# A change to a kernel

A Trainium2 kernel in raw Bass. Each change is traced through the code before it is run; then its result is given, and at the end why.

## The inputs

From the reference program:

~~~python
kernel_name = 'mk_gnn_resnorm_d4_gnn_r32_a871b1'
~~~

The reference program's inputs, by name, type and shape:

~~~text
x: float32 [50000, 96]
src: int32 [50000]
dst: int32 [50000]
edge_attr_32: float32 [50000, 32]
edge_attr_4: float32 [50000, 4]
L0_gnn_W0: float32 [2, 96, 96]
L0_gnn_b0: float32 [2, 96]
L0_gnn_W1: float32 [2, 96, 96]
L0_gnn_b1: float32 [2, 96]
L0_gnn_W2: float32 [2, 192, 96]
L0_gnn_b2: float32 [2, 96]
L1_gnn_qW: float32 [96, 96]
L1_gnn_kW: float32 [96, 96]
L1_gnn_vW: float32 [96, 96]
L2_gnn_W_node: float32 [96, 96]
L2_gnn_b_node: float32 [96]
L2_gnn_g_node: float32 [96]
L2_gnn_beta_node: float32 [96]
L2_gnn_W_edge: float32 [4, 96]
L2_gnn_b_edge: float32 [96]
L2_gnn_g_edge: float32 [96]
L2_gnn_beta_edge: float32 [96]
L2_gnn_W_msg: float32 [288, 96]
L2_gnn_b_msg: float32 [96]
L2_gnn_g_msg: float32 [96]
L2_gnn_beta_msg: float32 [96]
L3_gnn_We: float32 [32, 96]
L3_gnn_be: float32 [96]
L3_gnn_W1: float32 [96, 96]
L3_gnn_b1: float32 [96]
L3_gnn_W2: float32 [96, 96]
L3_gnn_b2: float32 [96]
L3_gnn_gamma: float32 [96]
L3_gnn_beta: float32 [96]
~~~

## The kernel

This version passes the check below. Parts that the changes do not touch are left out, as marked.

~~~python
import concourse.bass as bass
from concourse import mybir
from contextlib import ExitStack
F32 = mybir.dt.float32
I32 = mybir.dt.int32
ALU = mybir.AluOpType
ACT = mybir.ActivationFunctionType
AX = mybir.AxisListType
N = 50000
D = 96
W = D + 1
HEADS = 4
DH = D // HEADS
M = D + HEADS
P = 128
TILES = N // P
TAIL = N - TILES * P
GT = 3
GR = 10
LAPS = TILES // (GT * GR)
GROUPS = LAPS * GR
RING = 5
PAIRS = GROUPS // 2
STEP = 8
SLOTS = TILES + 2
DUMP = N
HALF_TABLE = SLOTS * 5 // 8
# ... lines 28 to 30 left out
class Phase(ExitStack):
    count = 0
    def __init__(self, nc):
        super().__init__()
        self.nc = nc
        Phase.count += 1
        self.tag = f"p{Phase.count}_"
        self.sems = []
    def sbuf(self, name, shape, dt):
        return self.enter_context(self.nc.sbuf_tensor(self.tag + name, shape, dt))
    def psum(self, name, shape, dt):
        return self.enter_context(self.nc.psum_tensor(self.tag + name, shape, dt))
    def semaphore(self, name):
# ... lines 44 to 51 left out
class Count:
    def __init__(self, ctx, nc, name, unit=1):
        self.sem = ctx.semaphore(name)
        self.unit = unit
        nc.sync.sem_inc(self.sem, START * unit)
    def done(self, g):
        return (g + (START + 1)) * self.unit
    def free(self, g, ring):
        return (g + (START + 1 - ring)) * self.unit
class DmaRing:
    def __init__(self, ctx, nc, name, dmas=1, pool=False, ring=RING):
        self.ring = ring
        self.sems = [ctx.semaphore(f"{name}{s}") for s in range(ring)]
        self.inc = 16 * dmas
        self.first = 1 if pool else 2
        if not pool:
            for s in self.sems:
                nc.sync.sem_inc(s, self.inc)
    def sem(self, k):
        return self.sems[k % self.ring]
    def done(self, i, k):
        return (i * (GR // self.ring) + (k // self.ring + self.first)) * self.inc
    def free(self, i, k):
        return (i * (GR // self.ring) + (k // self.ring + 1)) * self.inc
def wait_apart(eng, steady, *waits):
    held = [v if isinstance(v, int) else eng.snap(eng.to_reg(v)) for _, v in waits]
    eng.wait_ge(steady, 1)
    for (sem, _), value in zip(waits, held):
        eng.wait_ge(sem, value)
def laps(eng, stages):
    most = max(max(leads) if isinstance(leads, tuple) else leads for leads, _ in stages)
    def group(g):
        return (g // GR, g % GR, *(LAST if g == GROUPS else FULL)) if 0 <= g <= GROUPS else None
    def beside(g):
        for leads, step in stages:
            if isinstance(leads, tuple):
                groups = [group(g + lead) for lead in leads]
                if any(groups):
                    step(*groups)
            elif group(g + leads):
                step(*group(g + leads))
    for g in range(-most, 0):
        beside(g)
    with eng.Fori(0, LAPS - 1) as i:
        for k in range(GR):
            for leads, step in stages:
                if isinstance(leads, tuple):
                    step(*((i + (k + lead) // GR, (k + lead) % GR, *FULL) for lead in leads))
                else:
                    step(i + (k + leads) // GR, (k + leads) % GR, *FULL)
    for g in range(GROUPS - GR, GROUPS + 1):
        beside(g)
def group_rows(dram, g, T, rows):
    if rows == TAIL:
        return dram[TILES * P:N, :].rearrange("(t p) f -> p t f", t=1)
    return dram[bass.ds(g * (GT * P), GT * P), :].rearrange("(t p) f -> p t f", p=P)
def group_cols(dram, g, rows):
    if rows == TAIL:
        return dram[:, TILES * P:N]
    return dram[:, bass.ds(g * (GT * P), GT * P)]
class Chip:
    pass
def gnn(nc, given, out):
    with ExitStack() as ctx:
        def sb(name, shape, dt=F32):
            return ctx.enter_context(nc.sbuf_tensor(name, shape, dt))
        def dram(name, shape, dt=F32):
            return nc.dram_tensor(name, shape, dt, kind="Internal").ap()
        c = Chip()
        c.iota256 = sb("iota256", [P, 2 * P])
        c.tile_base = sb("tile_base", [P, SLOTS])
# ... lines 123 to 129 stand in the diff
        c.w_dst = sb("w_dst", [D, D])
        c.w_feat = sb("w_feat", [D, D])
        c.w_edge4 = sb("w_edge4", [5, D])
        c.w_node = sb("w_node", [D, D])
        c.w_edge32 = sb("w_edge32", [33, D])
        c.w1 = sb("w1", [D, D])
        c.w2 = sb("w2", [W, D])
        c.cols = sb("cols", [D, 10])
        c.stat = sb("stat", [D, GROUPS + 1, 6])
        c.stat_msg = sb("stat_msg", [D, GROUPS + 1, 6])
        c.hop_tab = dram("steps_dram", [(PAIRS + 1), 2 * STEP], I32)
        c.att = [dram(f"att{h}", [P * SLOTS, M]) for h in range(2)]
        x1, x2, x3, x4 = (dram(f"x{l}", [N, D]) for l in range(1, 5))
        x0 = given["x"]
        c.src, c.src_cols, c.dst, c.dst_cols = (given[k] for k in ("src", "src_cols", "dst", "dst_cols"))
        with ExitStack() as early:
# ... lines 146 to 153 left out
            with nc.sbuf_tensor("node_tab", [P, SLOTS, W], F32) as c.node_tab:
                load_and_index(nc, c, given)
                edge_norm(nc, c, given)
                gather_sum(nc, c, x0, clear=c.att)
# ... lines 158 to 162 left out
        with nc.sbuf_tensor("node_tab2", [P, SLOTS, W], F32) as c.node_tab:
# ... lines 164 to 173 left out
def load_and_index(nc, c, given):
    with Phase(nc) as ctx:
        def sb(name, shape, dt=F32):
            return ctx.sbuf(name, shape, dt)
        def sem(name):
            return ctx.semaphore(name)
# ... lines 180 to 186 left out
        step_rows = sb("step_rows", [PAIRS + 1, 2, STEP], I32)
# ... lines 188 to 191 left out
        mix = ctx.psum("mix", [P, 4, 512], F32)
# ... lines 193 to 209 left out
        tail = slice(TILES * P, N)
        src, dst = given["src"], given["dst"]
        @block.sync
        def _(sp):
            sp.wait_ge(filled, 4)
            loads = [(hops[0:PAIRS, :], dst[0:TILES * P].rearrange("(i f) -> i f", i=PAIRS)),
                     (hops[PAIRS:PAIRS + 1, 0:P], dst[N - P:N].rearrange("(o f) -> o f", o=1)),
# ... lines 217 to 227 left out
            sp.dma_start(c.steps[:], c.hop_tab.rearrange("(o i) k -> o (i k)", o=1)).then_inc(steps_in, 16)
            sp.wait_ge(steps_in, 16)
        @block.gpsimd
        def _(pool):
            nc.gpsimd.iota(c.iota256[:], pattern=[[1, 2 * P]], base=0, channel_multiplier=0,
                           allow_small_or_imprecise_dtypes=True)
            nc.gpsimd.iota(c.tile_base[:], pattern=[[P, SLOTS]], base=0, channel_multiplier=0,
# ... lines 235 to 244 left out
            nc.gpsimd.memset(flat(c.node_tab[:, HALF_TABLE:SLOTS, :]), 0.0)
# ... lines 246 to 260 left out
        def _(dve):
# ... lines 262 to 265 left out
            nc.vector.memset(c.zeros[:], 0.0)
# ... lines 267 to 292 left out
            nc.vector.memset(flat(c.node_tab[:, 0:HALF_TABLE, :]), 0.0)
class Norm:
    def __init__(self, ctx, nc, name):
        self.nc = nc
        self.mv = ctx.sbuf(f"{name}_mv", [D, 2], F32)
        self.inv = ctx.sbuf(f"{name}_inv", [D, 1], F32)
        self.root = ctx.sbuf(f"{name}_root", [D, 1], F32)
        self.stepped = ctx.semaphore(f"{name}_stepped")
        self.rooted = ctx.semaphore(f"{name}_rooted")
# ... lines 302 to 318 left out
def flat(ap):
    return ap.rearrange("p a b -> p (a b)")
def record(stat, g):
    return flat(stat[:, bass.ds(g, 1), :])
def edge_norm(nc, c, given):
    with Phase(nc) as ctx:
        def sb(name, shape, dt=F32):
            return ctx.sbuf(name, shape, dt)
        def sem(name):
            return ctx.semaphore(name)
# ... lines 329 to 332 left out
        h_ps = ctx.psum("h_ps", [P, 2, 512], F32)
        fold_ps = ctx.psum("fold_ps", [P, 512], F32)
        norm = Norm(ctx, nc, "edge")
        feats_in = DmaRing(ctx, nc, "feats_in")
# ... lines 337 to 339 left out
        ones_set = sem("ones_set")
# ... lines 341 to 344 left out
        def _(sp):
            def load(i, k, T, rows):
                g = i * GR + k
                wait_apart(nc.sync, ones_set, (multiplied.sem, multiplied.free(g, RING)))
                sp.dma_start(feats[0:4, k % RING, 0:T * rows], group_cols(given["edge4_t"], g, rows))\
                    .then_inc(feats_in.sem(k), 16)
            sp.wait_ge(ones_set, 1)
# ... lines 352 to 375 left out
        def _(dve):
            nc.vector.memset(feats[:], 1.0).then_inc(ones_set, 1)
# ... lines 378 to 383 left out
            dve.wait_ge(counted.sem, counted.done(GROUPS))
            norm.on_vector(dve, c.stat, column(c, "g_edge"), column(c, "beta_edge"), terms)
            dve.wait_ge(shift_set, 1)
            nc.vector.tensor_copy(shift_l[:, D:W], terms[:, 1:2]).then_inc(shift_set, 1)
            dve.wait_ge(folded, 1)
            nc.vector.tensor_copy(c.w_src[:], fold_ps[0:W, 0:D])
            nc.vector.tensor_scalar(c.w_feat[:], c.w_feat[:], terms[:, 0:1], None, ALU.mult)
def clear_table(nc, c):
    with Phase(nc) as ctx:
        block = ctx.enter_context(nc.Block())
        @block.vector
        def _(dve):
            nc.vector.memset(flat(c.node_tab[:, 0:HALF_TABLE, :]), 0.0)
        @block.gpsimd
# ... lines 398 to 408 stand in the diff
        self.added = Count(ctx, nc, "added")
# ... lines 410 to 424 stand in the diff
                nc.tensor.reg_load(more, c.steps[0:1, bass.ds(g * STEP + 4, 4)])
                for j in range(T):
                    count = nc.tensor.snap(more[j], min_val=0, max_val=TILES)
                    with nc.tensor.If(count > 0):
                        with nc.tensor.Fori(0, count):
                            nc.tensor.reg_add(far, far, 1)
                            now = nc.tensor.snap(far)
                            pe.wait_ge(self.far_matched, now)
                            nc.tensor.matmul(self.far_acc[:, 0:W], self.far_hot[0:rows, :], rows_of(k, j, rows),
                                             start=True, stop=True).then_inc(self.far_summed, 1)
                            pe.wait_ge(self.far_added, now)
# ... lines 436 to 447 stand in the diff
        far = nc.vector.alloc_register(self.tag + "far_steps_dve")
        near = [[nc.vector.alloc_register(self.tag + f"near_dve{s}_{j}") for j in range(4)] for s in range(2)]
        more = [nc.vector.alloc_register(self.tag + f"more_dve{j}") for j in range(4)]
        nc.vector.reg_mov(far, 0)
        first = {}
        def match(g, j, rows, base):
            t = g * GT + j
            dve.wait_ge(self.summed.sem, self.summed.free(t, GT))
            nc.vector.tensor_scalar(self.hot[0:rows, j, :], c.iota256[0:rows, :], c.tile_base[0:rows, bass.ds(base, 1)],
                                    c.dst_f[0:rows, bass.ds(t, 1)], ALU.add, ALU.is_equal).then_inc(self.hot_made.sem, 1)
        def add(g, k, j):
            t = g * GT + j
# ... lines 460 to 466 stand in the diff
            nc.vector.reg_load(near[k % 2], c.steps[0:1, bass.ds(g * STEP, 4)])
            match(g, 0, rows, nc.vector.snap(near[k % 2][0], min_val=0, max_val=TILES))
        def middle(i, k, T, rows):
            g = i * GR + k
            regs = near[k % 2]
            for j in range(T):
                first[j] = nc.vector.snap(regs[j], min_val=0, max_val=TILES)
            with nc.vector.If(nc.vector.snap(regs[3], min_val=0, max_val=TILES) > 0):
                nc.vector.reg_load(more, c.steps[0:1, bass.ds(g * STEP + 4, 4)])
                for j in range(T):
                    count = nc.vector.snap(more[j], min_val=0, max_val=TILES)
                    with nc.vector.If(count > 0):
                        with nc.vector.Fori(0, count) as n:
                            nc.vector.reg_add(far, far, 1)
# ... lines 481 to 483 left out
                            dve.wait_ge(self.added.sem, self.added.free(g * GT, 1))
                            nc.vector.tensor_scalar(self.far_hot[0:rows, :], c.iota256[0:rows, 0:P],
                                                    c.tile_base[0:rows, bass.ds(tile, 1)],
                                                    c.dst_f[0:rows, bass.ds(t, 1)], ALU.add, ALU.is_equal)\
                                .then_inc(self.far_matched, 1)
                            dve.wait_ge(self.far_summed, now)
                            at = c.node_tab[:, bass.ds(tile, 1), :]
                            nc.vector.tensor_tensor(at, at, self.far_acc[:, 0:W].rearrange("p (a b) -> p a b", a=1),
                                                    ALU.add).then_inc(self.far_added, 1)
                            dve.wait_ge(self.far_added, now)
            for j in range(1, T):
                match(g, j, rows, first[j])
                add(g, k, j - 1)
        def end(i, k, T, rows):
            add(i * GR + k, k, T - 1)
        return start, middle, end
def gather_sum(nc, c, x, edge32_t=None, clear=()):
    with Phase(nc) as ctx:
        def sb(name, shape, dt=F32):
            return ctx.sbuf(name, shape, dt)
        def sem(name):
            return ctx.semaphore(name)
        rows_in = sb("rows_in", [P, RING, GT, W])
        idx = sb("idx", [P, GR, GT], I32)
# ... lines 508 to 514 stand in the diff
            pre_ps = ctx.psum("pre_ps", [P, 2, 512], F32)
            feats_in = DmaRing(ctx, nc, "feats_in")
            pre_made = Count(ctx, nc, "pre_made")
            msg_made = Count(ctx, nc, "msg_made")
        block = ctx.enter_context(nc.Block())
        @block.sync
        def _(sp):
            def load(i, k, T, rows):
                g = i * GR + k
                if edge32_t is not None:
                    wait_apart(nc.sync, ones_set, (pre_made.sem, pre_made.free(g, GR)))
                else:
                    wait_apart(nc.sync, ones_set, (node_sum.summed.sem,
                                                   node_sum.summed.free(g * GT + GT - 1, GT * GR)))
                sp.dma_start(idx[0:rows, k % GR, 0:T], idx_cols(c.src_cols, c.src, g, rows))\
                    .then_inc(idx_in.sem(k), 16)
            def load_feats(i, k, T, rows):
                g = i * GR + k
                wait_apart(nc.sync, ones_set, (pre_made.sem, pre_made.free(g, RING)))
                sp.dma_start(feats[0:32, k % RING, 0:T * rows], group_cols(edge32_t, g, rows))\
                    .then_inc(feats_in.sem(k), 16)
            sp.wait_ge(ones_set, 1)
            laps(nc.sync, [(0, load)] if edge32_t is None else [(3, load), (0, load_feats)])
        @block.gpsimd
        def _(pool):
            used = pre_made if edge32_t is not None else node_sum.summed
# ... lines 541 to 544 left out
            def gather(i, k, T, rows):
                take.next_group(k, [used_at])
                idx_value, used_value = take.value(idx_at), take.value(used_at)
                pool.wait_ge(ones_set, 1)
# ... lines 549 to 555 left out
        def _(pe):
            pe.wait_ge(ones_set, 1)
            def pre(i, k, T, rows):
                g = i * GR + k
                pe.wait_ge(feats_in.sem(k), feats_in.done(i, k))
                pe.wait_ge(gathered.sem(k), gathered.done(i, k))
                pe.wait_ge(msg_made.sem, msg_made.free(g, 2))
                for j in range(T):
                    to = pre_ps[0:rows, k % 2, j * D:(j + 1) * D]
                    nc.tensor.matmul(to, feats[:, k % RING, j * P:j * P + rows], c.w_edge32[:], start=True, stop=False)
                    last = nc.tensor.matmul(to, c.ident[0:rows, 0:rows], rows_in[0:rows, k % RING, j, 0:D],
                                            start=False, stop=True)
                last.then_inc(pre_made.sem, 1)
            if edge32_t is not None:
                add_up = node_sum.on_tensor(pe, lambda k, j, rows: msg[0:rows, k % 2, j, :],
                                            lambda i, k: pe.wait_ge(msg_made.sem, msg_made.done(i * GR + k)))
            else:
                add_up = node_sum.on_tensor(pe, lambda k, j, rows: rows_in[0:rows, k % RING, j, :],
# ... lines 574 to 588 stand in the diff
                def rectify(i, k, T, rows):
                    g = i * GR + k
                    act.wait_ge(pre_made.sem, pre_made.done(g))
                    act.wait_ge(node_sum.summed.sem, node_sum.summed.free(g * GT + GT - 1, 2 * GT))
                    nc.scalar.activation(msg[0:rows, k % 2, 0:T, 0:D],
                                         pre_ps[0:rows, k % 2, 0:T * D].rearrange("p (a b) -> p a b", a=T),
                                         ACT.Relu).then_inc(msg_made.sem, 1)
                laps(nc.scalar, [(0, rectify)])
        @block.vector
        def _(dve):
            if edge32_t is not None:
                nc.vector.memset(feats[:], 1.0)
                nc.vector.memset(msg[:, :, :, D:W], 1.0)
            nc.vector.memset(rows_in[:, :, :, D:W], 1.0).then_inc(ones_set, 1)
            start, middle, end = node_sum.on_vector(dve)
            laps(nc.vector, [(0, middle), (1, start), (0, end)])
def idx_cols(cols, whole, g, rows):
    if rows == TAIL:
        return whole[TILES * P:N].rearrange("(p o) -> p o", o=1)
    return cols[:, bass.ds(g * GT, GT)]
def gather_tile(nc, to, table, idx):
    return nc.gpsimd.indirect_dma_start(out=to, out_offset=None, in_=table,
                                        in_offset=bass.IndirectOffsetOnAxis(ap=idx, axis=0))
class PoolTakes:
    def __init__(self, nc, tag):
        self.nc, self.tag = nc, tag
        self.rings = []
        self.made = 0
# ... lines 617 to 627 left out
    def value(self, at):
        return self.nc.gpsimd.snap(at[0])
class RowNorm:
    def __init__(self, ctx, nc, c, name, steady, factor=None):
        def sb(what, shape):
            return ctx.sbuf(f"{name}_{what}", shape, F32)
        self.nc, self.c, self.factor, self.steady = nc, c, factor, steady
        self.stat = sb("stat", [P, 2, GT, 6])
        self.mv = sb("mv", [P, 2, GT, 2])
        self.dev = sb("dev", [P, 2, GT])
        self.root = sb("root", [P, 2, GT])
        self.bias = sb("bias", [P, 2, GT])
        self.stat_made = Count(ctx, nc, f"{name}_stat_made")
        self.mv_made = Count(ctx, nc, f"{name}_mv_made")
        self.dev_made = Count(ctx, nc, f"{name}_dev_made")
        self.root_made = Count(ctx, nc, f"{name}_root_made")
        self.bias_made = Count(ctx, nc, f"{name}_bias_made")
    def records(self, g, b, T, rows, tile):
        for j in range(T):
            last = self.nc.vector.bn_stats(self.stat[0:rows, b, j, :], tile(j))
        last.then_inc(self.stat_made.sem, 1)
    def moments(self, g, b, T, rows):
        wait_apart(self.nc.vector, self.steady, (self.stat_made.sem, self.stat_made.done(g)))
        for j in range(T):
            last = self.nc.vector.bn_aggr(self.mv[0:rows, b, j, :], self.stat[0:rows, b, j, :])
        last.then_inc(self.mv_made.sem, 1)
# ... lines 654 to 668 left out
    def apply(self, act, g, b, T, rows, tile, to):
# ... lines 670 to 674 left out
        for j in range(T):
            bias = self.bias[0:rows, b, j:j + 1] if biased else 0.0
            last = self.nc.scalar.activation(to(j), tile(j), ACT.Identity if biased else ACT.Copy, bias=bias,
                                             scale=self.root[0:rows, b, j:j + 1])
        return last
def measure_rows(*parts):
    for norm, g, b, T, rows, tile in parts:
        norm.records(g, b, T, rows, tile)
    for norm, g, b, T, rows, _ in parts:
        norm.moments(g, b, T, rows)
def finish_rows(dve, *parts):
    for norm, g, b, T, rows in parts:
        norm.invert(dve, g, b, T, rows)
    for norm, g, b, T, rows in parts:
        norm.make_bias(dve, g, b, T, rows)
def take_sums(nc, c, steady, taken, used, sums, g, k, T):
    wait_apart(nc.gpsimd, steady, (used.sem, used.free(g, 2)))
    tiles = GT if T == GT else 2
# ... lines 693 to 699 stand in the diff
    return last
def mix_nodes(nc, c, x, x_out, layer, first):
    with Phase(nc) as ctx:
        def sb(name, shape, dt=F32):
            return ctx.sbuf(name, shape, dt)
        x_in = sb("x_in", [P, RING, GT, W])
        sums = sb("sums", [P, 2, GT, W])
        x_t = sb("x_t", [W, 2, GT * P])
        s_t = sb("s_t", [W, 2, GT * P])
        res = sb("res", [P, RING, GT, D])
        x_t_ps = ctx.psum("x_t_ps", [P, 2, 512], F32)
        s_t_ps = ctx.psum("s_t_ps", [P, 2, 512], F32)
        y_ps = ctx.psum("y_ps", [P, 2, 512], F32)
        ones_set = ctx.semaphore("ones_set")
        loaded = DmaRing(ctx, nc, "loaded")
        stored = DmaRing(ctx, nc, "stored")
# ... lines 716 to 722 left out
        spread = RowNorm(ctx, nc, c, "spread", ones_set, factor=D / (D - 1))
        if first is not None:
            first_in = sb("first_in", [P, RING, GT, D])
            z = sb("z", [P, 2, GT, D])
            first_loaded = DmaRing(ctx, nc, "first_loaded")
            z_made = Count(ctx, nc, "z_made")
            norm = RowNorm(ctx, nc, c, "norm", ones_set)
        block = ctx.enter_context(nc.Block())
        @block.sync
        def _(sp):
            def load(i, k, T, rows):
                g = i * GR + k
                wait_apart(nc.sync, ones_set, (x_turned.sem, x_turned.free(g, RING)))
                sp.dma_start(x_in[0:rows, k % RING, 0:T, 0:D], group_rows(x, g, T, rows)).then_inc(loaded.sem(k), 16)
                if first is not None:
                    wait_apart(nc.sync, ones_set, (z_made.sem, z_made.free(g, RING)))
                    sp.dma_start(first_in[0:rows, k % RING, 0:T, :], group_rows(first, g, T, rows))\
                        .then_inc(first_loaded.sem(k), 16)
            sp.wait_ge(ones_set, 1)
# ... lines 742 to 744 left out
        def _(pool):
            def take(i, k, T, rows):
                take_sums(nc, c, ones_set, taken, s_turned, sums, i * GR + k, k, T)
            laps(nc.gpsimd, [(0, take)])
        @block.tensor
        def _(pe):
# ... lines 751 to 760 left out
            def mix(i, k, T, rows):
# ... lines 762 to 766 left out
                for j in range(T):
                    to = y_ps[0:rows, k % 2, j * D:(j + 1) * D]
                    nc.tensor.matmul(to, x_t[:, k % 2, j * P:j * P + rows], c.mix_self[layer][:], start=True, stop=False)
                    last = nc.tensor.matmul(to, s_t[:, k % 2, j * P:j * P + rows], c.mix_near[layer][:],
                                            start=False, stop=True)
                last.then_inc(mixed.sem, 1)
            pe.wait_ge(ones_set, 1)
            laps(nc.tensor, [(1, turn), (0, mix)])
        @block.scalar
        def _(act):
# ... lines 777 to 792 left out
            def store(i, k, T, rows):
                g = i * GR + k
                act.wait_ge(res_made.sem, res_made.done(g))
                nc.scalar.dma_start(group_rows(x_out, g, T, rows), res[0:rows, k % RING, 0:T, :])\
# ... lines 797 to 806 left out
        def _(dve):
# ... lines 808 to 823 left out
            def join(i, k, T, rows):
# ... lines 825 to 828 left out
                for j in range(T):
                    last = nc.vector.scalar_tensor_tensor(z[0:rows, k % 2, j, :], y_ps[0:rows, k % 2, j * D:(j + 1) * D],
                                                          spread.root[0:rows, k % 2, j:j + 1],
                                                          first_in[0:rows, k % RING, j, :], ALU.mult, ALU.add)
                last.then_inc(z_made.sem, 1)
# ... lines 834 to 843 left out
            nc.vector.memset(x_in[:, :, :, D:W], 1.0).then_inc(ones_set, 1)
# ... lines 845 to 848 left out
def attention_edges(nc, c, x):
    with Phase(nc) as ctx:
        def sb(name, shape, dt=F32):
            return ctx.sbuf(name, shape, dt)
        def ps(name):
            return ctx.psum(name, [P, 512], F32)
# ... lines 855 to 864 left out
        pay = sb("pay", [P, 2, GT, M])
        same = sb("same", [P, RING, GT, P])
        before = sb("before", [P, GT, P])
# ... lines 868 to 870 left out
        total = sb("total", [P, RING, GT, M])
# ... lines 872 to 874 left out
        idx_in = DmaRing(ctx, nc, "idx_in", 2, ring=GR)
        sources_in = DmaRing(ctx, nc, "sources_in")
        gathered = DmaRing(ctx, nc, "gathered", 2 * GT, pool=True)
# ... lines 878 to 898 left out
        def _(sp):
# ... lines 900 to 906 left out
            def load_sources(i, k, T, rows):
# ... lines 908 to 910 left out
                row = (c.src[TILES * P:N] if rows == TAIL else c.src[bass.ds(g * (GT * P), GT * P)])
                sp.dma_start(sources[0:rows, k % RING, 0:n], row.rearrange("(o f) -> o f", o=1).to_broadcast([rows, n]))\
# ... lines 913 to 916 left out
        def _(pool):
# ... lines 918 to 921 left out
            added = [nc.gpsimd.alloc_register(f"added{h}") for h in range(2)]
            nc.gpsimd.iota(dump_rows[:], pattern=[[0, 1]], base=DUMP, channel_multiplier=1).then_inc(dump_set, 1)
            pool.wait_ge(dump_set, 1)
            for h in range(2):
                nc.gpsimd.indirect_dma_start(
                    out=c.att[h], out_offset=bass.IndirectOffsetOnAxis(ap=dump_rows[:], axis=0),
                    in_=flat(c.zeros[:])[:, 0:M], in_offset=None, compute_op=ALU.add).then_inc(scattered[h], 16)
                nc.gpsimd.reg_mov(added[h], 16)
# ... lines 930 to 933 left out
            def scatter(j, k, T, rows, total_value):
                h = (GT * k + j) % 2
                added_value = nc.gpsimd.snap(added[h])
# ... lines 937 to 941 left out
                nc.gpsimd.indirect_dma_start(
                    out=c.att[h], out_offset=bass.IndirectOffsetOnAxis(ap=target[0:rows, k % RING, j:j + 1], axis=0),
                    in_=total[0:rows, k % RING, j, :], in_offset=None, compute_op=ALU.add).then_inc(scattered[h], 16)
                nc.gpsimd.reg_add(added[h], added[h], 16)
            def move(of_gather, of_scatter):
                if of_gather:
                    _, k, T, rows = of_gather
                    take.next_group(k, [turned_at])
                    idx_value, turned_value = take.value(idx_at), take.value(turned_at)
                    pool.wait_ge(ready, 1)
                    pool.wait_ge(idx_in.sem(k), idx_value)
                    pool.wait_ge(turned.sem, turned_value)
                    for side in range(2):
                        gather(side, 0, k, T, rows)
                if of_scatter:
                    take.next_group(1, [total_at])
                    total_value = take.value(total_at)
                for j in range(GT):
                    if of_scatter and j < of_scatter[2]:
                        scatter(j, *of_scatter[1:], total_value)
# ... lines 962 to 968 stand in the diff
        def _(pe):
            def turn(i, k, T, rows):
                g = i * GR + k
                pe.wait_ge(gathered.sem(k), gathered.done(i, k))
                pe.wait_ge(s_copied.sem, s_copied.free(g, 1))
                transposed(nc, s_t_ps, T, rows, D, lambda j: rows_s[0:rows, k % RING, j, :], c.ident)
                pe.wait_ge(d_copied.sem, d_copied.free(g, 1))
                transposed(nc, d_t_ps, T, rows, D, lambda j: rows_d[0:rows, k % RING, j, :], c.ident)\
                    .then_inc(turned.sem, 1)
            def project(i, k, T, rows):
                g = i * GR + k
                pe.wait_ge(s_copied.sem, s_copied.done(g))
                pe.wait_ge(d_copied.sem, d_copied.done(g))
                pe.wait_ge(paid.sem, paid.free(g, 1))
                for j in range(T):
                    for n, (to, side) in enumerate(((q_ps, s_t), (k_ps, d_t), (v_ps, d_t))):
                        last = nc.tensor.matmul(to[0:rows, j * D:(j + 1) * D], side[:, k % 2, j * P:j * P + rows],
                                                c.qkv[:, n * D:(n + 1) * D], start=True, stop=True)
                last.then_inc(projected.sem, 1)
            def sum_up(i, k, T, rows):
# ... lines 989 to 991 left out
                for j in range(T):
                    last = nc.tensor.matmul(total_ps[0:rows, j * M:(j + 1) * M], same[0:rows, k % RING, j, 0:rows],
                                            pay[0:rows, k % 2, j, :], start=True, stop=True)
                last.then_inc(totalled.sem, 1)
# ... lines 996 to 998 left out
        def _(act):
# ... lines 1000 to 1005 left out
            def copy_q(i, k, T, rows):
# ... lines 1007 to 1009 left out
                nc.scalar.copy(flat(q[0:rows, 0:T, :]), q_ps[0:rows, 0:T * D]).then_inc(q_copied.sem, 1)
# ... lines 1011 to 1016 left out
            def copy_total(i, k, T, rows):
# ... lines 1018 to 1021 left out
                nc.scalar.copy(flat(total[0:rows, k % RING, 0:T, :]), total_ps[0:rows, 0:T * M]).then_inc(total_copied.sem, 1)
            laps(nc.scalar, [(2, copy_s), (1, copy_q), (1, weigh), (0, copy_total)])
        @block.vector
        def _(dve):
            def match(i, k, T, rows):
# ... lines 1027 to 1029 left out
                for j in range(T):
                    last = nc.vector.tensor_scalar(same[0:rows, k % RING, j, 0:rows],
                                                   sources[0:rows, k % RING, j * P:j * P + rows],
                                                   c.src_f[0:rows, bass.ds(g * GT + j, 1)], None, ALU.is_equal)
                last.then_inc(matched.sem, 1)
                dve.wait_ge(matched.sem, matched.done(g))
                dve.wait_ge(total_copied.sem, total_copied.free(g, RING))
                for j in range(T):
                    last = nc.vector.scalar_tensor_tensor(before[0:rows, j, 0:rows], same[0:rows, k % RING, j, 0:rows], 1.0,
                                                          c.lower[0:rows, 0:rows], ALU.mult, ALU.mult,
                                                          accum_out=repeats[0:rows, k % RING, j:j + 1])
                last.then_inc(counted.sem, 1)
                dve.wait_ge(counted.sem, counted.done(g))
                nc.vector.scalar_tensor_tensor(target_f[0:rows, k % RING, 0:T], repeats[0:rows, k % RING, 0:T], 0.0,
                                               c.to_dump[0:rows, bass.ds(g * GT, T)], ALU.is_gt, ALU.mult)\
# ... lines 1045 to 1047 left out
                nc.vector.tensor_tensor(target[0:rows, k % RING, 0:T], target_f[0:rows, k % RING, 0:T],
                                        c.src_f[0:rows, bass.ds(g * GT, T)], ALU.add).then_inc(aimed.sem, 1)
# ... lines 1050 to 1055 left out
            def score_edges(i, k, T, rows):
# ... lines 1057 to 1059 left out
                nc.vector.tensor_tensor(flat(qk[0:rows, 0:T, :]), flat(q[0:rows, 0:T, :]), k_ps[0:rows, 0:T * D],
# ... lines 1061 to 1063 left out
                nc.vector.tensor_reduce(score[0:rows, 0:T * HEADS],
                                        flat(qk[0:rows, 0:T, :]).rearrange("p (h f) -> p h f", f=DH), AX.X, ALU.add)\
# ... lines 1066 to 1069 left out
            def pay_edges(i, k, T, rows):
# ... lines 1071 to 1074 left out
                nc.vector.tensor_copy(pay[0:rows, k % 2, 0:T, D:M], w.rearrange("p (t h) -> p t h", h=HEADS))
                for j in range(T):
                    last = nc.vector.tensor_tensor(
                        pay[0:rows, k % 2, j, 0:D].rearrange("p (h f) -> p h f", f=DH),
                        v_ps[0:rows, j * D:(j + 1) * D].rearrange("p (h f) -> p h f", f=DH),
                        w[:, j * HEADS:(j + 1) * HEADS].rearrange("p (h o) -> p h o", o=1).to_broadcast([rows, HEADS, DH]),
                        ALU.mult)
                last.then_inc(paid.sem, 1)
            nc.vector.memset(before[:], 0.0).then_inc(ready, 1)
            laps(nc.vector, [(2, match), (2, copy_d), (1, score_edges), (1, pay_edges)])
def attention_nodes(nc, c, x, x_out):
    with Phase(nc) as ctx:
        def sb(name, shape, dt=F32):
            return ctx.sbuf(name, shape, dt)
        att_in = sb("att_in", [P, RING, GT, M])
        att_in2 = sb("att_in2", [P, RING, GT, M])
# ... lines 1091 to 1097 left out
        x_t_ps = ctx.psum("x_t_ps", [P, 2, 512], F32)
        f_ps = ctx.psum("f_ps", [P, 2, 512], F32)
        ready = ctx.semaphore("ready")
        loaded = DmaRing(ctx, nc, "loaded", 3)
        att_whole = Count(ctx, nc, "att_whole")
        stored = DmaRing(ctx, nc, "stored")
# ... lines 1104 to 1116 left out
        def _(sp):
            def load(i, k, T, rows):
                g = i * GR + k
                wait_apart(nc.sync, ready, (z_made.sem, z_made.free(g, RING)))
                for h, to in enumerate((att_in, att_in2)):
                    sp.dma_start(to[0:rows, k % RING, 0:T, :], group_rows(c.att[h], g, T, rows)).then_inc(loaded.sem(k), 16)
                sp.dma_start(x_in[0:rows, k % RING, 0:T, :], group_rows(x, g, T, rows)).then_inc(loaded.sem(k), 16)
# ... lines 1124 to 1142 left out
        def _(act):
# ... lines 1144 to 1160 left out
            def store(i, k, T, rows):
                g = i * GR + k
                act.wait_ge(res_made.sem, res_made.done(g))
                nc.scalar.dma_start(group_rows(x_out, g, T, rows), res[0:rows, k % RING, 0:T, :])\
# ... lines 1165 to 1169 left out
        def _(pool):
            def see(i, k, T, rows):
# ... lines 1172 to 1174 left out
                for j in range(T):
                    last = nc.gpsimd.tensor_tensor(
                        seen[0:rows, k % 2, j, :].rearrange("p (h f) -> p h f", f=DH),
                        att_in[0:rows, k % RING, j, 0:D].rearrange("p (h f) -> p h f", f=DH),
                        share[0:rows, k % 2, j, :].rearrange("p (h o) -> p h o", o=1).to_broadcast([rows, HEADS, DH]),
                        ALU.mult)
                last.then_inc(seen_made.sem, 1)
            laps(nc.gpsimd, [(0, see)])
        @block.vector
        def _(dve):
            nc.vector.memset(share[:], 0.0).then_inc(ready, 1)
            def add_up(i, k, T, rows):
                g = i * GR + k
                dve.wait_ge(loaded.sem(k), loaded.done(i, k))
                whole = flat(att_in[0:rows, k % RING, 0:T, :])
                nc.vector.tensor_tensor(whole, whole, flat(att_in2[0:rows, k % RING, 0:T, :]), ALU.add)\
                    .then_inc(att_whole.sem, 1)
            def divide(i, k, T, rows):
# ... lines 1193 to 1195 left out
                at = share[0:rows, k % 2, 0:T, :]
                nc.vector.tensor_scalar(at, att_in[0:rows, k % RING, 0:T, D:M], 1e-8, None, ALU.add)\
                    .then_inc(floored.sem, 1)
                dve.wait_ge(floored.sem, floored.done(g))
                nc.vector.reciprocal(at, at).then_inc(shared.sem, 1)
            def join(i, k, T, rows):
# ... lines 1202 to 1204 left out
                nc.vector.scalar_tensor_tensor(flat(z[0:rows, k % 2, 0:T, :]), flat(x_in[0:rows, k % RING, 0:T, :]), 2.0,
                                               flat(seen[0:rows, k % 2, 0:T, :]), ALU.mult, ALU.add)\
# ... lines 1207 to 1216 left out
def message_edges(nc, c, x, edge4_t):
    with Phase(nc) as ctx:
        def sb(name, shape, dt=F32):
            return ctx.sbuf(name, shape, dt)
# ... lines 1221 to 1227 left out
        m_t = sb("m_t", [D, 2, GT * P])
        msg = sb("msg", [P, 2, GT, W])
        s_t_ps, d_t_ps, f_t_ps, m_t_ps, msg_ps = (ctx.psum(n, [P, 512], F32)
                                                  for n in ("s_t_ps", "d_t_ps", "f_t_ps", "m_t_ps", "msg_ps"))
        ready = ctx.semaphore("ready")
        idx_in = DmaRing(ctx, nc, "idx_in", 2, ring=GR)
        feats_in = DmaRing(ctx, nc, "feats_in")
        gathered = DmaRing(ctx, nc, "gathered", 2 * GT, pool=True)
        turned = Count(ctx, nc, "turned")
        s_copied = Count(ctx, nc, "s_copied")
        d_copied = Count(ctx, nc, "d_copied")
        f_made = Count(ctx, nc, "f_made")
        multiplied = Count(ctx, nc, "multiplied")
        m_made = Count(ctx, nc, "m_made")
# ... lines 1242 to 1248 stand in the diff
            def load(i, k, T, rows):
                g = i * GR + k
                wait_apart(nc.sync, ready, (turned.sem, turned.free(g, GR)))
                sp.dma_start(idx[0:rows, k % GR, 0, 0:T], idx_cols(c.src_cols, c.src, g, rows))\
                    .then_inc(idx_in.sem(k), 16)
                sp.dma_start(idx[0:rows, k % GR, 1, 0:T], idx_cols(c.dst_cols, c.dst, g, rows))\
                    .then_inc(idx_in.sem(k), 16)
            def load_feats(i, k, T, rows):
                g = i * GR + k
                wait_apart(nc.sync, ready, (turned.sem, turned.free(g, RING)))
                sp.dma_start(feats[0:4, k % RING, 0:T * rows], group_cols(edge4_t, g, rows)).then_inc(feats_in.sem(k), 16)
            sp.wait_ge(ready, 1)
            laps(nc.sync, [(3, load), (0, load_feats)])
        @block.gpsimd
# ... lines 1263 to 1278 left out
        def _(pe):
# ... lines 1280 to 1302 left out
            def turn_back(i, k, T, rows):
# ... lines 1304 to 1306 left out
                for j in range(T):
                    last = nc.tensor.transpose(msg_ps[0:rows, j * D:(j + 1) * D], m_t[:, k % 2, j * P:j * P + rows],
                                               c.ident[0:D, 0:D])
                last.then_inc(turned_back.sem, 1)
            add_up = node_sum.on_tensor(pe, lambda k, j, rows: msg[0:rows, k % 2, j, :],
# ... lines 1312 to 1315 left out
        def _(act):
# ... lines 1317 to 1328 left out
            def copy_back(i, k, T, rows):
                g = i * GR + k
                act.wait_ge(turned_back.sem, turned_back.done(g))
                act.wait_ge(node_sum.summed.sem, node_sum.summed.free(g * GT + GT - 1, 2 * GT))
# ... lines 1333 to 1336 left out
        def _(dve):
# ... lines 1338 to 1349 left out
            start, middle, end = node_sum.on_vector(dve)
            laps(nc.vector, [(3, copy_d), (2, count), (0, middle), (1, start), (0, end)])
def message_nodes(nc, c, x, x_out):
    with Phase(nc) as ctx:
        def sb(name, shape, dt=F32):
            return ctx.sbuf(name, shape, dt)
# ... lines 1356 to 1368 left out
        x_t_ps = ctx.psum("x_t_ps", [P, 2, 512], F32)
        s_t_ps = ctx.psum("s_t_ps", [P, 2, 512], F32)
        f_t_ps = ctx.psum("f_t_ps", [P, 512], F32)
        z_ps = ctx.psum("z_ps", [P, 2, 512], F32)
        small_ps = ctx.psum("small_ps", [P, 512], F32)
# ... lines 1374 to 1379 left out
        loaded = DmaRing(ctx, nc, "loaded")
        stored = DmaRing(ctx, nc, "stored")
# ... lines 1382 to 1393 left out
        def _(sp):
            def load(i, k, T, rows):
                g = i * GR + k
                wait_apart(nc.sync, ready, (x_turned.sem, x_turned.free(g, RING)))
                sp.dma_start(x_in[0:rows, k % RING, 0:T, 0:D], group_rows(x, g, T, rows)).then_inc(loaded.sem(k), 16)
# ... lines 1399 to 1407 left out
        def _(pe):
# ... lines 1409 to 1430 left out
            def join(i, k, T, rows):
# ... lines 1432 to 1435 left out
                for j in range(T):
                    to = z_ps[0:rows, k % 2, j * D:(j + 1) * D]
                    at = slice(j * P, j * P + rows)
                    nc.tensor.matmul(to, x_t[:, k % 2, at], keep_x[:], start=True, stop=False)
                    nc.tensor.matmul(to, s_t[:, k % 2, at], scale_m[:], start=False, stop=False)
                    last = nc.tensor.matmul(to, f_t[:, k % 2, at], scale_n[:], start=False, stop=True)
                last.then_inc(joined.sem, 1)
            laps(nc.tensor, [(3, turn), (2, project), (1, join)])
        @block.scalar
        def _(act):
# ... lines 1446 to 1463 left out
            def store(i, k, T, rows):
                g = i * GR + k
                act.wait_ge(res_made.sem, res_made.done(g))
                nc.scalar.dma_start(group_rows(x_out, g, T, rows), res[0:rows, k % RING, 0:T, :])\
# ... lines 1468 to 1498 left out
def mlp_nodes(nc, c, x):
    with Phase(nc) as ctx:
        def sb(name, shape, dt=F32):
            return ctx.sbuf(name, shape, dt)
# ... lines 1503 to 1506 left out
        h_t_ps = ctx.psum("h_t_ps", [P, 2, 512], F32)
        r_t_ps = ctx.psum("r_t_ps", [P, 2, 512], F32)
        h2_t_ps = ctx.psum("h2_t_ps", [P, 512], F32)
        h2_ps = ctx.psum("h2_ps", [P, 2, 512], F32)
        ready = ctx.semaphore("ready")
        loaded = DmaRing(ctx, nc, "loaded")
# ... lines 1513 to 1523 left out
        def _(sp):
            def load(i, k, T, rows):
                g = i * GR + k
                wait_apart(nc.sync, ready, (h_made.sem, h_made.free(g, RING)))
                sp.dma_start(x_in[0:rows, k % RING, 0:T, :], group_rows(x, g, T, rows)).then_inc(loaded.sem(k), 16)
# ... lines 1529 to 1531 left out
        def _(pool):
            def join(i, k, T, rows):
                g = i * GR + k
                wait_apart(nc.gpsimd, ready, (loaded.sem(k), loaded.done(i, k)), (turned.sem, turned.free(g, 2)))
                nc.gpsimd.tensor_tensor(h[0:rows, k % 2, 0:T, :], x_in[0:rows, k % RING, 0:T, :],
                                        c.node_tab[0:rows, bass.ds(g * GT, T), 0:D], ALU.add).then_inc(h_made.sem, 1)
            laps(nc.gpsimd, [(0, join)])
        @block.tensor
        def _(pe):
# ... lines 1541 to 1552 left out
            def two(i, k, T, rows):
# ... lines 1554 to 1559 left out
                for j in range(T):
                    last = nc.tensor.matmul(h2_ps[0:rows, k % 2, j * D:(j + 1) * D], r_t[:, k % 2, j * P:j * P + rows],
                                            c.w2[:], start=True, stop=True)
                last.then_inc(second.sem, 1)
# ... lines 1564 to 1580 left out
        def _(dve):
# ... lines 1582 to 1586 left out
            def keep(i, k, T, rows):
# ... lines 1588 to 1590 left out
                nc.vector.tensor_copy(c.node_tab[0:rows, bass.ds(g * GT, T), 0:D],
# ... lines 1592 to 1594 left out
def out_nodes(nc, c, x, out):
    with Phase(nc) as ctx:
        def sb(name, shape, dt=F32):
            return ctx.sbuf(name, shape, dt)
# ... lines 1599 to 1606 left out
        rows_ps = ctx.psum("rows_ps", [P, 512], F32)
# ... lines 1608 to 1611 left out
        loaded = DmaRing(ctx, nc, "loaded")
        stored = DmaRing(ctx, nc, "stored")
# ... lines 1614 to 1620 left out
        def _(sp):
            def load(i, k, T, rows):
                g = i * GR + k
                wait_apart(nc.sync, ready, (z_made.sem, z_made.free(g, RING)))
                sp.dma_start(x_in[0:rows, k % RING, 0:T, :], group_rows(x, g, T, rows)).then_inc(loaded.sem(k), 16)
# ... lines 1626 to 1629 left out
        def _(pe):
            pe.wait_ge(diag_made, 2)
            for n in range(2):
                last = nc.tensor.matmul(rows_ps[:, n * D:(n + 1) * D], c.ones[0:D, :], diag[:, n, :], start=True, stop=True)
            last.then_inc(spread_out, 1)
        @block.gpsimd
        def _(pool):
            def multiply(i, k, T, rows):
                g = i * GR + k
                wait_apart(nc.gpsimd, ready, (z_made.sem, z_made.free(g, 2)))
                nc.gpsimd.tensor_tensor(scaled[0:rows, k % 2, 0:T, :], c.node_tab[0:rows, bass.ds(g * GT, T), 0:D],
# ... lines 1641 to 1644 left out
        def _(act):
# ... lines 1646 to 1651 left out
            def store(i, k, T, rows):
                g = i * GR + k
                act.wait_ge(res_made.sem, res_made.done(g))
                nc.scalar.dma_start(group_rows(out, g, T, rows), res[0:rows, k % RING, 0:T, :])\
# ... lines 1656 to 1660 left out
        def _(dve):
# ... lines 1662 to 1666 left out
            for n, to in enumerate((scale, shift)):
                for j in range(GT):
                    last = nc.vector.tensor_copy(to[:, j, :], rows_ps[:, n * D:(n + 1) * D])
            last.then_inc(ready, 1)
            def add_shift(i, k, T, rows):
                g = i * GR + k
                dve.wait_ge(scaled_made.sem, scaled_made.done(g))
                u = flat(scaled[0:rows, k % 2, 0:T, :])
                nc.vector.tensor_tensor(u, u, flat(shift[0:rows, 0:T, :]), ALU.add).then_inc(shifted.sem, 1)
            def join(i, k, T, rows):
# ... lines 1677 to 1680 left out
                nc.vector.scalar_tensor_tensor(flat(z[0:rows, k % 2, 0:T, :]), flat(scaled[0:rows, k % 2, 0:T, :]), 0.0,
                                               flat(x_in[0:rows, k % RING, 0:T, :]), ALU.max, ALU.add)\
# ... lines 1683 to 1689 left out
def wait_stores(sp, stored):
    for k in range(RING):
        last = max(g for g in range(GROUPS + 1) if g % RING == k)
        sp.wait_ge(stored.sem(k), stored.done(last // GR, last % GR))
def given_arrays(np, inputs):
# ... lines 1695 to 1699 left out
    unit = np.zeros((1, W), np.float32)
# ... lines 1701 to 1723 left out
def kernel(**inputs):
# ... lines 1725 to 1731 left out
    out = nc.dram_tensor("out", (N, D), F32, kind="ExternalOutput").ap()
# ... lines 1733 to 1735 left out
~~~

## The check

Each version is built for the chip and then run in the instruction-level simulator with its race detector on. The run must end, and the outputs must be finite and agree with the reference within bounds. A version can fail by a data race, a semaphore race, a deadlock, NaN or inf, wrong values, a read of memory that it has not written, or a refusal by the build. The simulator fills memory that was never written with NaN and refuses most reads of bytes that still belong to an earlier tile.

## Change 1, to the kernel above

~~~diff
--- before.py
+++ after.py
@@ -123,7 +123,7 @@
         c.ident = sb("ident", [P, P])
         c.ones = sb("ones", [P, P])
         c.eps = sb("eps", [P, 1])
-        c.zeros = sb("zeros", [P, GT, W])
+        c.zeros = sb("zeros", [P, GT, M])
         c.dst_f = sb("dst_f", [P, TILES + 1])
         c.steps = sb("steps", [1, (GROUPS + 2) * STEP], I32)
         c.w_src = sb("w_src", [W, D])
@@ -398,11 +398,12 @@
         def _(pool):
             nc.gpsimd.memset(flat(c.node_tab[:, HALF_TABLE:SLOTS, :]), 0.0)
 class NodeSum:
-    def __init__(self, ctx, nc, c):
+    def __init__(self, ctx, nc, c, banks):
         self.nc, self.c, self.tag = nc, c, ctx.tag
         self.hot = ctx.sbuf("hot", [P, GT, 2 * P], F32)
         self.far_hot = ctx.sbuf("far_hot", [P, P], F32)
-        self.acc = ctx.psum("acc", [P, 2, 512], F32)
+        self.banks = banks
+        self.acc = ctx.psum("acc", [P, banks, 512], F32)
         self.far_acc = ctx.psum("far_acc", [P, 512], F32)
         self.hot_made = Count(ctx, nc, "hot_made")
         self.summed = Count(ctx, nc, "summed")
@@ -410,15 +411,19 @@
         self.far_matched = ctx.semaphore("far_matched")
         self.far_summed = ctx.semaphore("far_summed")
         self.far_added = ctx.semaphore("far_added")
+    def acc_of(self, k, j):
+        return self.acc[:, (GT * k + j) % self.banks, 0:2 * W]
     def on_tensor(self, pe, rows_of, wait_rows):
         nc, c = self.nc, self.c
         far = nc.tensor.alloc_register(self.tag + "far_steps_pe")
         any_far = nc.tensor.alloc_register(self.tag + "any_far_pe")
         more = [nc.tensor.alloc_register(self.tag + f"more_pe{j}") for j in range(4)]
         nc.tensor.reg_mov(far, 0)
+        def load_flag(g):
+            nc.tensor.reg_load(any_far, c.steps[0:1, bass.ds(g * STEP + 3, 1)])
+        load_flag(0)
         def step(i, k, T, rows):
             g = i * GR + k
-            nc.tensor.reg_load(any_far, c.steps[0:1, bass.ds(g * STEP + 3, 1)])
             some = nc.tensor.snap(any_far, min_val=0, max_val=TILES)
             wait_rows(i, k)
             with nc.tensor.If(some > 0):
@@ -436,12 +441,14 @@
             for j in range(T):
                 t = g * GT + j
                 pe.wait_ge(self.hot_made.sem, self.hot_made.done(t))
-                pe.wait_ge(self.added.sem, self.added.free(t, 2))
+                pe.wait_ge(self.added.sem, self.added.free(t, self.banks))
                 for h in range(2):
-                    last = nc.tensor.matmul(self.acc[:, (GT * k + j) % 2, h * W:(h + 1) * W],
+                    last = nc.tensor.matmul(self.acc_of(k, j)[:, h * W:(h + 1) * W],
                                             self.hot[0:rows, j, h * P:(h + 1) * P], rows_of(k, j, rows),
                                             start=True, stop=True)
                 last.then_inc(self.summed.sem, 1)
+                if j == 1:
+                    load_flag(g + 1)
         return step
     def on_vector(self, dve):
         nc, c = self.nc, self.c
@@ -460,7 +467,7 @@
             dve.wait_ge(self.added.sem, self.added.free(t, 1))
             dve.wait_ge(self.summed.sem, self.summed.done(t))
             at = c.node_tab[:, bass.ds(first[j], 2), :]
-            nc.vector.tensor_tensor(at, at, self.acc[:, (GT * k + j) % 2, 0:2 * W].rearrange("p (a b) -> p a b", a=2),
+            nc.vector.tensor_tensor(at, at, self.acc_of(k, j).rearrange("p (a b) -> p a b", a=2),
                                     ALU.add).then_inc(self.added.sem, 1)
         def start(i, k, T, rows):
             g = i * GR + k
@@ -508,7 +515,7 @@
         idx_in = DmaRing(ctx, nc, "idx_in", ring=GR)
         gathered = DmaRing(ctx, nc, "gathered", GT, pool=True)
         ones_set = sem("ones_set")
-        node_sum = NodeSum(ctx, nc, c)
+        node_sum = NodeSum(ctx, nc, c, GT)
         if edge32_t is not None:
             feats = sb("feats", [33, RING, GT * P])
             msg = sb("msg", [P, 2, GT, W])
@@ -574,15 +581,21 @@
                                             lambda i, k: pe.wait_ge(gathered.sem(k), gathered.done(i, k)))
             laps(nc.tensor, [(1, pre), (0, add_up)] if edge32_t is not None else [(0, add_up)])
         if clear:
-            cleared = sem("cleared")
+            cleared = DmaRing(ctx, nc, "cleared", len(clear))
+            dump_cleared = sem("dump_cleared")
             @block.scalar
             def _(act):
-                width, times = 280, SLOTS * M // 280
+                def zero(i, k, T, rows):
+                    g = i * GR + k
+                    wait_apart(nc.scalar, ones_set, (node_sum.summed.sem, node_sum.summed.done(g * GT)))
+                    for table in clear:
+                        nc.scalar.dma_start(group_rows(table, g, T, rows), c.zeros[0:rows, 0:T, :])\
+                            .then_inc(cleared.sem(k), 16)
+                laps(nc.scalar, [(0, zero)])
                 for table in clear:
-                    nc.scalar.dma_start(table.rearrange("(p a) f -> p (a f)", p=P).rearrange("p (a b) -> p a b", b=width),
-                                        flat(c.zeros[:])[:, 0:width].rearrange("p (o b) -> p o b", o=1)
-                                        .to_broadcast([P, times, width])).then_inc(cleared, 16)
-                act.wait_ge(cleared, 16 * len(clear))
+                    nc.scalar.dma_start(table[N:N + P, :], c.zeros[:, 0, :]).then_inc(dump_cleared, 16)
+                wait_stores(act, cleared)
+                act.wait_ge(dump_cleared, 16 * len(clear))
         if edge32_t is not None:
             @block.scalar
             def _(act):
@@ -693,7 +706,7 @@
     at = c.node_tab[:, bass.ds(g * GT, tiles), :]
     nc.gpsimd.tensor_copy(sums[:, k % 2, 0:tiles, :], at).then_inc(taken.sem, 1)
     wait_apart(nc.gpsimd, steady, (taken.sem, taken.done(g)))
-    nc.gpsimd.tensor_copy(at, c.zeros[:, 0:tiles, :])
+    nc.gpsimd.tensor_copy(at, c.zeros[:, 0:tiles, 0:W])
 def transposed(nc, to, T, rows, cols, tile, ident):
     for j in range(T):
         last = nc.tensor.transpose(to[0:cols, j * P:j * P + rows], tile(j), ident[0:rows, 0:rows])
@@ -962,7 +975,7 @@
                     if of_gather and 0 < j + 1 < of_gather[2]:
                         for side in range(2):
                             gather(side, j + 1, *of_gather[1:])
-            laps(nc.gpsimd, [((3, 0), move)])
+            laps(nc.gpsimd, [((4, 0), move)])
             for h in range(2):
                 pool.wait_ge(scattered[h], 16 * (1 + (TILES + 2 - h) // 2))
         @block.tensor
@@ -1242,7 +1255,7 @@
         counted = Count(ctx, nc, "counted")
         turned_back = Count(ctx, nc, "turned_back")
         msg_made = Count(ctx, nc, "msg_made")
-        node_sum = NodeSum(ctx, nc, c)
+        node_sum = NodeSum(ctx, nc, c, 2)
         block = ctx.enter_context(nc.Block())
         @block.sync
         def _(sp):
~~~

### Trace

1. The diff, in order.
 - `c.zeros` goes from [P, 3, 97] to [P, 3, 100], 36 more bytes per partition.
 - `NodeSum` takes `banks`; `acc` becomes [P, banks, 512], indexed by `(GT * k + j) % self.banks`.
 - `any_far` is loaded once before the loop, then after tile j == 1 for group g + 1.
 - The accumulator wait is `added.free(t, self.banks)`; `add` reads through `acc_of`.
 - `gather_sum` passes GT, 3 banks; `message_edges` passes 2.
 - The table clear becomes one DMA per group and table on the scalar queue, with ring `cleared` and semaphore `dump_cleared`.
 - `take_sums` slices `0:W`.
 - The attention `move` leads go from (3, 0) to (4, 0).

2. `c.zeros`. `memset(c.zeros[:], 0.0)` covers the new shape in an earlier phase. The dump seed reads `flat(c.zeros[:])[:, 0:M]`, 100 of 300 columns. `take_sums` copies `c.zeros[:, 0:tiles, 0:W]` into `at`, [P, tiles, 97]; shapes match for tiles 3 and 2. Pool reads and writes SBUF only. The growth is 36 bytes and the whole sum cannot be formed because many allocations are left out.

3. PSUM space. Each [P, n, 512] F32 tensor takes n banks of 2 KiB, and the Trainium skill's PSUM page gives 8 per partition. `gather_sum` with edges: acc 3, far_acc 1, pre_ps 2, total 6. `message_edges`: five single banks, acc 2, far_acc 1, total 8. Both fit, and the second explains why it stays at 2.

4. Bank rotation. With t = 30i + 3k + j, (3k + j) % 3 = t % 3, and modulo 2 equals t % 2, since 30i divides by both.
 - Does PE overwrite a bank before DVE has read it? Tile t = 3 waits `added.free(3, 3)`, which is START + 1, met after tile 0's add. Tiles 0 to 2 pass on START.
 - Tile 390 (tail, j = 0, bank 0) waits for tile 387, also bank 0.
 - DVE reads bank t only after `summed.done(t)`. While PE writes t + 1 or t + 2 the banks differ, so no collision arises.
 - `first_mm` of the second half clears the bits, not the data, of the first half in the bank; neither half accumulates further, so the values stand.

5. Hot rows and order. `match` waits `summed.free(t, GT)`, so slot j is rewritten only after tile t - 3 was multiplied. DVE runs middle(g): match 1, add 0, match 2, add 1; then match(g+1, 0), which waits for summed(3g); then add 2. PE needs hot(3g+2), made before add 1. No cycle follows. The far path waits `added.free(g * GT, 1)`, all earlier adds, which stand earlier on DVE, and uses its own `far_acc`.

6. The flag register. `load_flag(0)` comes before `laps`; step(0) snaps `any_far`. Group 0 then loads flag 1 after tile 1. In the loop, g = 9 at i = 0 loads 10, read by the next trip; g = 119 at i = 11 loads 120, read by the unrolled end. g = 129 loads 130. The tail has T = 1, so no load of 131 occurs.
 - Indices: 130 * 8 + 3 = 1043, below 132 * 8 = 1056.
 - Can a snap go stale? `some` is snapped anew in each step, after the load and before the next one. The far branch loads `more`, other registers. The bytes of `c.steps` come from the first phase, where SP waits `steps_in`.

7. Clearing, coverage. `group_rows(table, g, T, rows)` gives 384 rows as [128, 3, 100], equal to `c.zeros[0:128, 0:3, :]`. The tail is [80, 1, 100] against `c.zeros[0:80, 0:1, :]`. Groups 0 to 129 write rows 0 to 49919, the tail 49920 to 49999, and the dump DMA 50000 to 50127.
 - Rows 50128 to 50175 are no longer written. Does anything read them? `attention_nodes` loads group rows up to N. The seed scatter goes to `base=DUMP, channel_multiplier=1`, 50000 to 50127. The edge scatter's target is `target_f + src_f`, where `c.to_dump` is set in lines left out; the seed pattern names 128 dump rows only. The printed lines show no read of the remaining 48.

8. Clearing, waits. Act waits `summed.done(g * GT)`: first START + 1, last START + 391, reached by the tail tile. PE does not depend on Act in the call with `clear`, as `edge32_t` is None there, so no cycle. The DMAs write disjoint rows.
 - `inc` is 32. For slot 0 the last group is 130: done(13, 0) = (26 + 0 + 2) * 32 = 896. Groups 0, 5, ..., 130 are 27, giving 864, plus the initial 32: 896. Slot 1, group 126: (24 + 1 + 2) * 32 = 864 = 26 * 32 + 32.
 - The DMA page warns that DMAs sharing a semaphore can fill each other's count below the total. Each wait here asks for the entire total, so no partial fill meets it. `dump_cleared` waits for 32 from two DMAs, also the total.

9. Where does the initial 32 come from? `DmaRing.__init__` runs `nc.sync.sem_inc(s, self.inc)`, and `cleared` is made after `nc.Block()` was entered and after the sync body. All other printed rings in this phase are made before the block. If that increment ran in sync's stream before the block or after its loads, the total would still be reached, because nothing in the zero loop waits on `cleared`. If it were placed after the block's end or left unreachable, Act would stop at 864 of 896. The placement belongs to the builder and no line decides it; it remains the main uncertainty.

10. Lead 4 in attention. Pool step s gathers s + 4 and scatters s. Ring 5: group s + 4 takes the slot of s - 1. The wait on `turned` comes from `take.value(turned_at)`, set up in lines left out; by its register name it follows turned(s - 1) for a ring of 5.
 - Could that deadlock? turn(s - 1) needs gathered(s - 1), issued at step s - 5, and s_copied(s - 2). On Act, copy_s(s - 2) follows copy_total(s - 5), whose slot concerns scatter(s - 10). None needs scatter(s).
 - First trips: g = -4 gathers 0 with no scatter, up to g = -1 gathering 3; g = 0 gathers 4 and scatters 0. Inside the loop the last gather is 119 + 4 = 123, still full. After it, g = 126 gathers the tail 130, and g = 127 to 130 only scatter.
 - The idx ring is 10 deep, so four groups ahead fit. The SP order is partly left out, but its printed message twin, load at lead 3, shows no reliance on scatter.

11. Weighing. Banks, flag pipelining, clear coverage and semaphore totals hold by hand. The riskiest new access is the clear's ring: its closing wait `wait_stores(act, cleared)` matches all increments exactly, provided the mid-block `sem_inc` executes during the block. If it did not, a hang would come first. The printed lines support a forecast of passing, with that reservation.

Verdict before the run: it passes the check (chance of passing: 69 in 100).

### Result

The version deadlocked.

~~~text
DeadlockException: Deadlock detected!
simulate(): machine quiescent with 5 timeline(s) still parked — deadlock:
  The program has branches, so an instruction said to be still to come may never run.
  Core 0: ACT is stuck at I-3475 (EventSemaphore, just after kernel.py:596): p3_cleared0 (Sem122) is 864 and must be >= 896. Everything found on this core that adds to it has run; ACT I-3469 (DMACopy, kernel.py:592) is the last in program order.
  Core 0: DVE is stuck at I-7704 (EventSemaphore, just after kernel.py:470): barrier_Pool_Activation_PE_DVE_SP_release (Sem97) is 0 and must be >= 1. PL I-7709 (EventSemaphore, just before kernel.py:49) would add 4, but comes 1 instruction after I-7708, where PL is stuck; 23 more instructions would add to it.
  Core 0: PE is stuck at I-7702 (EventSemaphore, just after kernel.py:446): barrier_Pool_Activation_PE_DVE_SP_release (Sem97) is 0 and must be >= 1. PL I-7709 (EventSemaphore, just before kernel.py:49) would add 4, but comes 1 instruction after I-7708, where PL is stuck; 23 more instructions would add to it.
  Core 0: PL is stuck at I-7708 (EventSemaphore, just before kernel.py:49): barrier_Pool_Activation_PE_DVE_SP_gather (Sem96) is 3 and must be >= 4. ACT I-7699 (Drain) would add 1, but comes 4 instructions after I-3475, where ACT is stuck; 92 more instructions would add to it.
  ... the rest is left out
~~~

## Trying a fix

Step 9 names the fault: ACT finds `p3_cleared0` at 864, short of 896 by exactly the initial 32, because `cleared` is built after `nc.Block()` is entered. The ring can be built before the block, as the other rings are.

~~~diff
--- before.py
+++ after.py
@@ -517,4 +517,7 @@
         ones_set = sem("ones_set")
         node_sum = NodeSum(ctx, nc, c, GT)
+        if clear:
+            cleared = DmaRing(ctx, nc, "cleared", len(clear))
+            dump_cleared = sem("dump_cleared")
         if edge32_t is not None:
             feats = sb("feats", [33, RING, GT * P])
@@ -582,6 +585,4 @@
             laps(nc.tensor, [(1, pre), (0, add_up)] if edge32_t is not None else [(0, add_up)])
         if clear:
-            cleared = DmaRing(ctx, nc, "cleared", len(clear))
-            dump_cleared = sem("dump_cleared")
             @block.scalar
             def _(act):
~~~

The five initial increments of 32 now stand before the block, as those of the other rings do, so slot 0 reaches 864 + 32 = 896. No semaphore or byte is added. The remaining risk is a later fault that the hang hid: with lead 4 a gather no longer follows the scatter one group later, and an order that rested on lead 3 would be lost. The waits that settle this are left out. Chance of passing: 77 in 100.

The patched version passed the check.

The pass confirms that `cleared` built ahead of the block gets its starting credit and that the phase ends; the patched version was not run on a chip. The patch cures the fault and gives up no part of the change. Moving `dump_cleared` was not tested alone: its wait counts DMA increments only, without a starting credit. The forecast's worry about lead 4 rested on left-out waits; this check reported no race there.

## Why change 1 failed

The rule that decides the case: an increment that a wait inside the block counts has to be issued where its engine executes it; for an engine that has its own body in the block, that is before the block is entered or inside that body, and not, as here for SP, in the open block between the bodies. It is inferred from the message, the code and the pass of the patched version; the lines that place such an instruction are not printed. In the failing version `nc.sync.sem_inc(s, self.inc)` is issued outside any engine body of an open block, likely where SP does not execute it before the wait.

Before the change these lines were safe because `cleared = sem("cleared")` had no starting credit: its wait, `16 * len(clear)`, counted the DMAs alone. A chip running the failing version would likely hang on the same unmet wait (not run).

The trace in hindsight. Step 9 reached the exact place and the exact number, "Act would stop at 864 of 896", then closed it with "no line decides it", and step 11 forecast a pass on the proviso that the increment "executes during the block". That the increment would count was assumed.

The printed code spoke against it. Work inside a block is issued from functions such as `def _(sp):` under `@block.sync`, but this constructor is called from the bare function, after the sync body closed. The printed constructions of `DmaRing` and `Count` stand before the first engine body of their phases; this ring alone departs from that. Step 9 noted the difference but did not count it as evidence against the change.

Step 11's "matches all increments exactly" holds only with the starting credit. The arithmetic of step 8 is right, and the patched version passes with its totals unchanged.

To carry over. When a change creates a semaphore helper whose constructor issues an instruction, such as a starting `sem_inc`, check that it is built before the block is entered, or in the body of the engine that issues the instruction, ahead of what needs it. Count separately the total that a final wait needs without that starting credit.
